# A change to a kernel

A Trainium2 kernel in raw Bass. Each change is traced through the code before it is run; then its result is given, and at the end why.

## The inputs

The reference program's inputs, by name, type and shape:

~~~text
L0_attn_x: float32 [8, 256, 128]
L0_attn_norm_w: float32 [128]
L0_attn_in_proj_w: float32 [772, 128]
L0_attn_conv_w: float32 [256, 4]
L0_attn_conv_b: float32 [256]
L0_attn_A_log: float32 [4]
L0_attn_D: float32 [4]
L0_attn_dt_bias: float32 [4]
L0_attn_out_proj_w: float32 [128, 256]
L0_ffn_norm_gamma: float32 [128]
L0_ffn_slot_norm_gamma: float32 [128]
L0_ffn_slot_embeds: float32 [8, 64, 128]
L0_ffn_w1: float32 [8, 128, 512]
L0_ffn_b1: float32 [8, 512]
L0_ffn_w2: float32 [8, 512, 128]
L0_ffn_b2: float32 [8, 128]
L0_c: float32 [8, 128]
L0_wmod: float32 [128, 768]
~~~

## The kernel

This version passes the check below. Parts that the changes do not touch are left out, as marked.

~~~python
import concourse.bass as bass
from concourse import mybir
from contextlib import ExitStack
def kernel_body(
    nc: bass.Bass,
    x: bass.AP,
    norm_w: bass.AP,
    in_proj_w: bass.AP,
    conv_w: bass.AP,
    conv_b: bass.AP,
    A_log: bass.AP,
    D: bass.AP,
    dt_bias: bass.AP,
    out_proj_w: bass.AP,
    norm_gamma: bass.AP,
    slot_norm_gamma: bass.AP,
    slot_embeds: bass.AP,
    w1: bass.AP,
    b1: bass.AP,
    w2: bass.AP,
    b2: bass.AP,
    c: bass.AP,
    wmod: bass.AP,
    out: bass.AP,
):
    fp32, bf16, fp16 = mybir.dt.float32, mybir.dt.bfloat16, mybir.dt.float16
    ALU = mybir.AluOpType
    ACT = mybir.ActivationFunctionType
    AX = mybir.AxisListType
    B, L, DM = x.shape
    H = A_log.shape[0]
    DI = out_proj_w.shape[1]
    HD = DI // H
    TAPS = conv_w.shape[1]
    E, S, _ = slot_embeds.shape
    HID = w1.shape[2]
    P = 128
    CT = DI // P
    NT = L // P
    SL = E * S
    MT = SL // P
    HC = HID // P
    BP = 2
    TP = BP * NT
    W = BP * L
    LN_EPS, RMS_EPS, NORM_FLOOR = 1e-5, 1e-6, 1e-12
    ROWS = in_proj_w.shape[0]
    ROW_BLOCKS = ROWS // P
    Z0, X0, B0, C0 = 0, DI, 2 * DI, 2 * DI + P
    DT0 = 2 * DI + 2 * P
    ATANH = [1.0, 0.3333333366026371, 0.19999853165964765, 0.14296178997154504, 0.10853287900394966,
             0.1161216461223146]
    PART_ROW = 32
    ctx = ExitStack()
    with ctx:
        def sb(name, shape, dt=fp32):
            return ctx.enter_context(nc.sbuf_tensor(name, shape, dt))
        per_pass = {}
        def sem(name, count=1):
            per_pass[name] = count
            return name, [ctx.enter_context(nc.semaphore(f"{name}_{j}")) for j in range(2)]
        def wait(eng, s, j, it, k=None):
            name, sems = s
            n = per_pass[name]
            eng.wait_ge(sems[j], it * n + (n if k is None else k))
        def wait_before(eng, s, j, it):
            name, sems = s
            if it:
                eng.wait_ge(sems[j], it * per_pass[name])
# ... lines 70 to 100 left out
        RCB = RB2 + E
        RNW = RCB + CT
        RG, RSG = RNW + 1, RNW + 2
        VR = RSG + 1
# ... lines 105 to 116 left out
        def two(name, shape, dt=fp32):
            return [sb(f"{name}{j}", shape, dt) for j in range(2)]
# ... lines 119 to 131 left out
        BT = two("BT", [P, W])
        CTr = two("CTr", [P, W])
        dv = two("dv", [P, 8, TP * H])
        Q = two("Q", [P, TP, P], bf16)
# ... lines 136 to 140 left out
        xn2tok = two("xn2tok", [P, TP, P + 1])
        rshift = two("rshift", [P, NT], bf16)
        cshift = two("cshift", [P, MT], bf16)
        rcs = two("rcs", [P, MT])
        lt_sb = [t[:, 0:NT, :] for t in seg_e]
        e_disp = [t[:, 0:NT, :] for t in seg_m]
        dtx = [t[:, :, :].rearrange("p k t -> p (k t)").rearrange("p (t c) -> p t c", t=TP) for t in xcT]
        xn2T = CTr
        slots = [t[:, :].rearrange("p (m d) -> p m d", m=MT) for t in BT]
        bank = [ctx.enter_context(nc.psum_tensor(f"bank{i}", [P, 512], fp32)) for i in range(8)]
        s_c, s_vec, s_wmod, s_wmod_b, s_w, s_dt, s_wo, s_se, s_small = [
            ctx.enter_context(nc.semaphore(n))
            for n in ("s_c", "s_vec", "s_wmod", "s_wmod_b", "s_w", "s_dt", "s_wo", "s_se", "s_small")]
        s_pool = ctx.enter_context(nc.semaphore("s_pool"))
        s_pe0 = ctx.enter_context(nc.semaphore("s_pe0"))
        s_dve0 = ctx.enter_context(nc.semaphore("s_dve0"))
        s_act0 = ctx.enter_context(nc.semaphore("s_act0"))
        s_ready = ctx.enter_context(nc.semaphore("s_ready"))
        s_mod = ctx.enter_context(nc.semaphore("s_mod"))
        s_eo_ones = ctx.enter_context(nc.semaphore("s_eo_ones"))
# ... lines 161 to 202 left out
        xn2T_done = sem("xn2T_done", 2)
        lt_ps = sem("lt_ps", 4)
        lt_done = sem("lt_done", 4)
        rshift_done = sem("rshift_done", 2)
        ls_ps = sem("ls_ps", 4)
        cshift_done = sem("cshift_done", 2)
# ... lines 209 to 215 left out
        STEPS = {"norm1": 2, "rest": 18}
# ... lines 217 to 227 left out
        s_rows_bc = ctx.enter_context(nc.semaphore("s_rows_bc"))
        eo_sum = ctx.enter_context(nc.semaphore("eo_sum"))
        eo_ps = ctx.enter_context(nc.semaphore("eo_ps"))
        eo_done = ctx.enter_context(nc.semaphore("eo_done"))
# ... lines 232 to 234 left out
        rden_done = ctx.enter_context(nc.semaphore("rden_done"))
        rden = two("rden", [P, NT])
        mod_dram = nc.dram_tensor("mod_dram", (B, 6 * P), fp32, kind="Internal").ap()
        PASSES = B // (2 * BP)
        EARLY = B - BP
# ... lines 240 to 242 left out
        N_VEC, N_SMALL = 16 * 6, 16 * (3 + H)
        POOL_IDENT, POOL_IDENT_B, POOL_ALL = 2, 12, 16
        POOL_SE = POOL_ALL + 2
        PE_C, PE_MOD, PE_W, PE_VEC, PE_ROWS, PE_WO, PE_SE = 1, (2, 5), 3, 4, 6, 7, 8
        DVE_C, DVE_CS, DVE_VEC, DVE_G, DVE_ROWS, DVE_GATED = 1, 3, 4, 5, 6, 10
        ACT_TANH = 1
        ACT_WIN = ACT_TANH + 2
        ACT_SE = ACT_WIN + MT
        ACT_SE_UNIT = ACT_SE + 1
        ACT_SMALL = ACT_SE_UNIT + 1
        ACT_WO = ACT_SMALL + 1
        ACT_SN = ACT_WO + 1
        ACT_RSM = ACT_SN + 1
        def pipeline(eng, visits, once=()):
            todo = sorted([(turns[j + 2 * it], n, j, it) for n, (turns, _) in enumerate(visits)
                           for it in range(PASSES) for j in range(2)]
                          + [(turn, n, None, None) for n, (turn, _) in enumerate(once)])
            for _, n, j, it in todo:
                if j is None:
                    once[n][1]()
                    continue
                visits[n][1](j, it)
        def of_batch(bi):
            return slice(bi * NT, (bi + 1) * NT)
        def tile_cols(t, n=P):
            return slice(t * n, t * n + n)
# ... lines 269 to 273 left out
            def load_x(j, it):
                sp.dma_start(xin[j][:, :, :], x_v[:, bass.ds(it * 2 * TP + j * TP, TP), :]).then_inc(x_in[1][j], 16)
# ... lines 276 to 292 left out
            def load_mods(j, it):
                m0 = 2 if it == 0 else 0
                for bi in range(BP):
                    sp.dma_start(mods_bc[j][:, bi, m0:5, :].rearrange("p m d -> p (m d)"),
                                 mod_dram[bass.ds(it * 2 * BP + (j * BP + bi), 1), m0 * P:5 * P].broadcast_to((P, (5 - m0) * P))
                                 ).then_inc(mods_in[1][j], 16)
# ... lines 299 to 303 left out
            def next_x(j, it):
                if it == 0:
                    return
                wait_before(sp, basis_done, j, it)
                load_x(j, it)
            def next_mods(j, it):
                if it == 0:
                    return
                wait_before(sp, h2_done, j, it)
                load_mods(j, it)
            def send_parts(j, it):
                wait(sp, ksm_done, j, it)
                if j == 1 and it == 0:
                    sp.wait_ge(s_act0, ACT_RSM)
                wait_before(sp, y_ps, j, it)
                sp.dma_start(rsm[j][0:3, :, :], ksm[j][PART_ROW:PART_ROW + 3 * H, :]).then_inc(rsm_in[1][j], 16)
            pipeline(sp, [((4, 3, 2, 5), next_x), ((6, 7, 8, 9), next_mods), ((0, 1, 10, 11), send_parts)])
            def load_w1(j, it):
                sp.dma_start(w1_sb[j][:, :], w1[bass.ds(it * 2 + j, 1), :, :].rearrange("o d h -> d (o h)")
                             ).then_inc(w1_in[1][j], 16)
            def load_w2(j, it):
                sp.dma_start(w2_sb[j][:, :, :],
                             w2[bass.ds(it * 2 + j, 1), :, :].rearrange("o (c p) d -> p (o c) d", p=P)
                             ).then_inc(w2_in[1][j], 16)
# ... lines 328 to 377 left out
            def slot_roots():
                pool.wait_ge(s_act0, ACT_SE)
                nc.gpsimd.tensor_scalar(se_r[:, :], se_ss[:, :], NORM_FLOOR ** 2 / DM, None, ALU.max).then_inc(s_pool, 1)
                pool.wait_ge(s_pool, POOL_ALL + 1)
                nc.gpsimd.tensor_tensor(se_r[:, :], se_r[:, :], neg_half[:, 0:MT], ALU.pow).then_inc(s_pool, 1)
            def inverse_root(kind, done, at, ready, src, k, tiles):
                def visit(j, it):
                    wait(pool, done, j, it, k)
                    nc.gpsimd.tensor_scalar(root[j][:, tiles], src(j)[:, tiles],
                                            (LN_EPS, RMS_EPS, NORM_FLOOR ** 2 / DM)[kind], None,
                                            ALU.max if kind == 2 else ALU.add).then_inc(pool_own[1][j], 1)
                    wait(pool, pool_own, j, it, at)
                    nc.gpsimd.tensor_tensor(root[j][:, tiles], root[j][:, tiles], neg_half[:, tiles], ALU.pow
                                            ).then_inc(ready[1][j], 1)
                return visit
            def var_root(bi):
                return inverse_root(0, var2_done, POOL_VAR + bi, var_root_done, variances, bi + 1, of_batch(bi))
            def ms_root(bi):
                return inverse_root(2, ms2_done, POOL_MS + bi, ms_root_done, mean_squares, bi + 1, of_batch(bi))
            def add_basis(j, it):
                wait(pool, h_done, j, it)
                wait(pool, mods_in, j, it)
                for bi in range(BP):
                    t = slice(bi * NT, (bi + 1) * NT)
                    q = nc.gpsimd.tensor_tensor(basis[j][:, t, :], hh[j][:, t, :],
                                                mods_bc[j][:, bi, 2, :].unsqueeze(1).broadcast_to((P, NT, P)), ALU.mult)
                q.then_inc(pool_own[1][j], 1)
                wait(pool, pool_own, j, it, POOL_BASIS)
                nc.gpsimd.tensor_tensor(basis[j][:, :, :], basis[j][:, :, :], xin[j][:, :, :], ALU.add
                                        ).then_inc(basis_done[1][j], 1)
            variances = lambda j: mv[j][:, :, 1]
            mean_squares = lambda j: ms[j][:, :]
            def gate_weights(j, it):
                if it == 0:
                    pool.wait_ge(s_act0, ACT_WO)
                wait_before(pool, o_ps, j, it)
                for bi in range(BP):
                    q = nc.gpsimd.tensor_tensor(wo_gated[j][:, bi, :, :], woT[:, :, :],
                                                mods_bc[j][:, bi, 2, :].unsqueeze(1).broadcast_to((P, CT, P)), ALU.mult)
                q.then_inc(basis_done[1][j], 1)
# ... lines 418 to 460 left out
        def _(pe):
            def mm(o, lhsT, rhs, start=True, stop=True):
                return nc.tensor.matmul(o, lhsT, rhs, start=start, stop=stop)
# ... lines 464 to 470 left out
            def first_mods(j):
                o = bank[5 + j][:, :].rearrange("p (b m d) -> p b m d", b=BP, m=2)
                for bi in range(BP):
                    b = j * BP + bi
                    nc.tensor.matmul(o[:, bi, :, :].rearrange("p m d -> p (m d)"), cs[:, b:b + 1].broadcast_to((P, P)),
                                     wmod_sb[:, 0:2 * P], start=bi == 0, stop=False, skip_group_check=True)
                nc.tensor.matmul(o[:, :, 1, :], one.broadcast_to((P, P)), one.unsqueeze(1).broadcast_to((P, BP, P)),
                                 start=False, stop=True, skip_group_check=True).then_inc(s_pe0, 1)
# ... lines 479 to 486 left out
            def mod_products():
                pe.wait_ge(s_wmod_b, 16)
                mm(bank[7][0:B, 0:3 * P], cs[:, :], wmod_sb[:, 0:3 * P], stop=False)
                mm(bank[7][0:B, P:2 * P], one.broadcast_to((P, B)), one.broadcast_to((P, P)), start=False)
                mm(bank[4][0:B, 0:3 * P], cs[:, :], wmod_sb[:, 3 * P:6 * P], stop=False)
                mm(bank[4][0:B, P:2 * P], one.broadcast_to((P, B)), one.broadcast_to((P, P)), start=False
                   ).then_inc(s_pe0, 1)
            def t_wo():
                pe.wait_ge(s_dve0, DVE_ROWS)
                pe.wait_ge(s_wo, 16)
                for k in range(CT):
                    q = nc.tensor.transpose(bank[7][:, tile_cols(k)], wo_nat[:, tile_cols(k)], ident[:, :])
                q.then_inc(s_pe0, 1)
            def t_slot_embeds():
                pe.wait_ge(s_act0, ACT_SE_UNIT)
                for m in range(MT):
                    q = nc.tensor.transpose(bank[4][:, tile_cols(m)], se_nat[:, m, :], ident[:, :])
                q.then_inc(s_pe0, 1)
            pe.wait_ge(s_pool, POOL_ALL)
            def t_xn(j, it):
                wait(pe, xn_done, j, it)
                wait_before(pe, comb_done, j, it)
                if j == 1 and it == 0:
                    pe.wait_ge(s_act0, ACT_WO)
                for t in range(TP):
                    q = nc.tensor.transpose(bank[4 * j + 3][:, tile_cols(t)], xntok[j][:, t, 0:P], ident[:, :])
                q.then_inc(xnT_ps[1][j], 1)
            def t_xn2(bi):
                def visit(j, it):
                    wait(pe, xn2_done, j, it, bi + 1)
                    for n in range(NT):
                        q = nc.tensor.transpose(bank[4 * j + bi][:, L + n * P:L + (n + 1) * P],
                                                xn2tok[j][:, bi * NT + n, 0:P], ident[:, :])
                    q.then_inc(xn2T_ps[1][j], 1)
                return visit
# ... lines 522 to 534 left out
            def project2(j, it):
                wait(pe, nabs_done, j, it)
                mm(bank[4 * j + 3][:, :], winT[:, C0:C0 + P], xnT[j][:, :]).then_inc(proj_ps[1][j], 1)
                wait(pe, xbc_done, j, it, 3)
                mm(bank[4 * j + 2][:, :], winT[:, Z0:Z0 + P], xnT[j][:, :]).then_inc(z_ps[1][j], 1)
            def project3(j, it):
                wait(pe, xbc_done, j, it, 4)
                mm(bank[4 * j + 3][:, :], winT[:, Z0 + P:Z0 + 2 * P], xnT[j][:, :]).then_inc(z_ps[1][j], 1)
            def scores(j, it):
                wait(pe, xbc_done, j, it)
                for bi in range(BP):
                    wait(pe, conv_done, j, it, bi + 1)
                    o = bank[4 * j + bi]
                    t0 = bi * L
                    mm(o[:, 0:L], BT[j][:, t0:t0 + P], CTr[j][:, t0:t0 + L])
                    mm(o[:, L:L + P], BT[j][:, t0 + P:t0 + L], CTr[j][:, t0 + P:t0 + L]).then_inc(g_ps[1][j], 1)
            def running_sums(j, it):
                wait(pe, w_done, j, it)
                wait(pe, silu_done, j, it, 1)
                o = bank[4 * j + 2]
                mm(o[:, 0:TP * H], causal[:, :], dv[j][:, WD, :], stop=False)
                w4 = dv[j][:, WD, :].rearrange("p (b n h) -> p b n h", b=BP, n=NT)
                o4 = o[:, 0:TP * H].rearrange("p (b n h) -> p b n h", b=BP, n=NT)
                mm(o4[:, :, 1, :], ones_sq[:, :], w4[:, :, 0, :], start=False).then_inc(cum_ps[1][j], 1)
            def part_rows(j, it):
                wait(pe, parts_done, j, it)
                o = bank[4 * j + 2][:, :].bitcast(bf16)
                for t in range(TP):
                    q = nc.tensor.transpose(o[:, tile_cols(t)], Q[j][:, t, :], ident_b[:, :])
                q.then_inc(parts_ps[1][j], 1)
            def t_xh(j, it):
                for bi in range(BP):
                    wait(pe, g_done, j, it, bi + 1)
                    wait(pe, silu_done, j, it, 4)
                    for n in range(NT):
                        for k in range(CT):
                            t = bi * NT + n
                            q = nc.tensor.transpose(bank[4 * j + bi][:, tile_cols(n * CT + k)],
                                                    xhT[j][:, k, tile_cols(t)], ident[:, :])
                    q.then_inc(xht_ps[1][j], 1)
            def segment(f):
                def visit(j, it):
                    bi, g = divmod(f, 3)
                    o = bank[4 * j + 2 + f % 2]
                    if f == 0:
                        wait(pe, ksm_done, j, it)
                        wait(pe, rsm_in, j, it)
                    if f == 1:
                        wait(pe, silu_done, j, it, 2)
                    if f >= 2:
                        wait(pe, seg_done, j, it, f - 1)
                    if g < 2:
                        mm(o[:, :], ksm[j][:, bi * L:bi * L + P],
                           rsm[j][:, 2 * g:2 * g + 2, bi * L:(bi + 1) * L], stop=False)
                        mm(o[:, :].rearrange("p (h t) -> p h t", h=2)[:, :, 0:P], ident_b[:, :],
                           future[:, :].unsqueeze(1).broadcast_to((P, 2, P)), start=False).then_inc(seg_ps[1][j], 1)
                    else:
                        mm(o[:, :], ksm[j][:, bi * L + P:bi * L + L],
                           rsm[j][:, :, bi * L + P:(bi + 1) * L], stop=False)
                        mm(o[:, :].rearrange("p (h t) -> p h t", h=H), ident_b[:, :],
                           future[:, :].unsqueeze(1).broadcast_to((P, H, P)), start=False).then_inc(seg_ps[1][j], 1)
                return visit
            def y_of(bi):
                def visit(j, it):
                    wait(pe, dtx_done, j, it, bi + 1)
                    if it == 0:
                        pe.wait_ge(s_act0, ACT_SMALL)
                    for k in range(CT):
                        nc.tensor.matmul(bank[4 * j + bi][:, k * L:(k + 1) * L], diag_d[:, k, :],
                                         xhT[j][:, k, bi * L:(bi + 1) * L], start=k == 0, stop=False,
                                         skip_group_check=True)
                    wait(pe, m_done, j, it, 3 * bi + 3)
                    for g in range(NT):
                        for h in range(H):
                            o = bank[4 * j + bi][(h % 2) * HD:(h % 2 + 1) * HD, (h // 2) * L:(h // 2 + 1) * L]
                            if g == 0:
                                s = seg_m[j][:, h // 2, (h % 2) * L:(h % 2 + 1) * L]
                            else:
                                o, s = o[:, P:L], seg_m[j][:, 2, tile_cols(h)]
                            q = nc.tensor.matmul(o, dtx[j][:, bi * NT + g, h * HD:(h + 1) * HD], s, start=False,
                                                 stop=g == NT - 1, skip_group_check=True)
                    q.then_inc(y_ps[1][j], 1)
                return visit
            def project_out(bi):
                def visit(j, it):
                    wait(pe, yg_done, j, it, bi + 1)
                    wait(pe, basis_done, j, it)
                    for n in range(NT):
                        t = bi * NT + n
                        for k in range(CT):
                            q = mm(bank[4 * j + bi][:, tile_cols(n)], xhT[j][:, k, tile_cols(t)], wo_gated[j][:, bi, k, :],
                                   start=k == 0, stop=k == CT - 1)
                    q.then_inc(o_ps[1][j], 1)
                return visit
            def by_token(j, bi, n):
                return bank[4 * j + (2, 0)[bi] + n]
            def by_slot(j, bi, n):
                return bank[4 * j + (0, 2)[bi] + n]
            def logits(bi):
                def visit(j, it):
                    wait(pe, xn2T_done, j, it, bi + 1)
                    if bi:
                        wait(pe, comb_done, j, it, 2)
                    else:
                        wait(pe, seg_done, j, it)
                    for n in range(NT):
                        mm(by_token(j, bi, n)[:, :], xn2T[j][:, tile_cols(bi * NT + n)],
                           snT[:, :]).then_inc(lt_ps[1][j], 1)
                return visit
            def t_logits(bi):
                def visit(j, it):
                    if bi:
                        wait(pe, slotsT_done, j, it, bi)
                    else:
                        wait(pe, xn2T_done, j, it, 2)
                    wait(pe, lt_done, j, it, 2 * bi + 2)
                    for m in range(MT):
                        o = by_slot(j, bi, m // 2)
                        for n in range(NT):
                            at = (m % 2) * L + n * P
                            q = nc.tensor.matmul(o[:, at:at + P], lt_sb[j][:, n, tile_cols(m)], ident[:, :],
                                                 is_transpose=True, start=at == 0, stop=at == 512 - P,
                                                 skip_group_check=True)
                        if m % 2:
                            q.then_inc(ls_ps[1][j], 1)
                return visit
            def shifts(bi):
                def visit(j, it):
                    wait(pe, rshift_done, j, it, bi + 1)
                    wait(pe, cshift_done, j, it, bi + 1)
                    for n in range(NT):
                        for m in range(MT):
                            q = nc.tensor.matmul(by_token(j, bi, n)[:, tile_cols(m)],
                                                 cshift[j][:, m:m + 1].broadcast_to((P, P)), neg_ident[:, :],
                                                 start=False, stop=True, skip_group_check=True)
                        q.then_inc(shift_ps[1][j], 1)
                    for m2 in range(2):
                        for n in range(NT):
                            q = nc.tensor.matmul(by_slot(j, bi, m2)[:, :].rearrange("p (m t) -> p m t", m=2)[:, :, tile_cols(n)],
                                                 rshift[j][:, n:n + 1].broadcast_to((P, P)),
                                                 neg_ident[:, :].unsqueeze(1).broadcast_to((P, 2, P)),
                                                 start=False, stop=True, skip_group_check=True)
                        q.then_inc(shift_ps[1][j], 1)
                return visit
            def fill_slots(bi):
                def visit(j, it):
                    wait(pe, disp_done, j, it, 2 * bi + 2)
                    for m in range(MT):
                        o = by_token(j, bi, m // 2)[:, (m % 2) * (P + 1):(m % 2 + 1) * (P + 1)]
                        for n in range(NT):
                            q = mm(o, e_disp[j][:, n, tile_cols(m)], xn2tok[j][:, bi * NT + n, :],
                                   start=n == 0, stop=n == NT - 1)
                        if m % 2:
                            q.then_inc(slots_ps[1][j], 1)
                return visit
            def t_slots(bi):
                def visit(j, it):
                    wait(pe, slots_done, j, it, bi + 1)
                    wait(pe, comb_done, j, it, 2 * bi + 2)
                    for m in range(MT):
                        q = nc.tensor.transpose(bank[4 * j + 2][:, tile_cols(m)], slots[j][:, m, :], ident[:, :])
                    q.then_inc(slotsT_ps[1][j], 1)
                return visit
# ... lines 698 to 710 left out
            def early_hidden():
                wait(pe, slotsT_done, 0, PASSES - 1)
                wait(pe, slotsT_done, 1, 0)
                wait(pe, w1_in, 0, 0)
                for k in range(HC):
                    nc.tensor.matmul(bank[k][:, 0:EARLY * S], w1_sb[0][:, tile_cols(k)],
                                     slotsT[:, 0, 0:EARLY, :].rearrange("p b s -> p (b s)"),
                                     start=True, stop=False, skip_group_check=True)
# ... lines 719 to 722 left out
            def hidden(it):
                for j in range(2):
                    wait(pe, w1_in, j, it)
                    b0 = EARLY if it == 0 and j == 0 else 0
                    for k in range(HC):
                        if j == 0:
                            wait_before(pe, gelu_done, 1, it)
                        else:
                            wait(pe, gelu_done, 0, it, k + 1)
                        nc.tensor.matmul(bank[k][:, b0 * S:], w1_sb[j][:, tile_cols(k)],
                                         slotsT[:, it * 2 + j, b0:, :].rearrange("p b s -> p (b s)"),
                                         start=b0 == 0, stop=True, skip_group_check=True).then_inc(hid_ps[1][j], 1)
# ... lines 735 to 755 left out
            def combine(b):
                j, it = b % 2, b // 2
                for n in range(NT):
                    for m in range(MT):
                        q = mm(bank[2 * j + n][:, 0:P + 1], combT[:, b, m, tile_cols(n)], eo[:, b, m, :],
                               start=m == 0, stop=m == MT - 1)
                    q.then_inc(comb_out_ps[1][j], 1)
# ... lines 763 to 769 left out
        def _(act):
            A = nc.scalar.activation
# ... lines 772 to 786 left out
            def rsm_rows(j):
                act.wait_ge(s_pool, POOL_ALL)
                return A(rsm[j][:, :, :], blk[:, 1, :].unsqueeze(2).broadcast_to((P, H, W)), ACT.Copy)
            rsm_rows(0)
            def slot_squares():
                act.wait_ge(s_se, 16)
                for m in range(MT):
                    A(se_sq[:, :], se_nat[:, m, :], ACT.Square, scale=float(DM) ** -0.5,
                      accum_out=se_ss[:, m:m + 1]).then_inc(s_act0, 1)
                    act.wait_ge(s_act0, ACT_SE - MT + m + 1)
            def scale_win():
                act.wait_ge(s_dve0, DVE_VEC)
                act.wait_ge(s_pe0, PE_W)
                w = vecT[:, RNW:RNW + 1]
                A(winT[:, 0:512], bank[1][:, :], ACT.Identity, scale=w).then_inc(s_act0, 1)
                A(winT[:, 512:ROWS], bank[2][:, 0:ROWS - 512], ACT.Identity, scale=w).then_inc(s_act0, 1)
            def unit_slots():
                act.wait_ge(s_pool, POOL_SE)
                for m in range(MT):
                    q = A(se_nat[:, m, :], se_nat[:, m, :], ACT.Identity, scale=se_r[:, m:m + 1])
                q.then_inc(s_act0, 1)
            def copy_wo():
                act.wait_ge(s_pe0, PE_WO)
                A(woT[:, :, :], bank[7][:, 0:CT * P].rearrange("p (k d) -> p k d", k=CT), ACT.Copy).then_inc(s_act0, 1)
            def copy_sn():
                act.wait_ge(s_dve0, DVE_G)
                act.wait_ge(s_pe0, PE_SE)
                A(snT[:, :], bank[4][:, :], ACT.Identity, scale=g_all[:, :]).then_inc(s_act0, 1)
            def small_rows():
                act.wait_ge(s_small, N_SMALL)
                A(expA_t[:, :], expA_row[:, :], ACT.Exp)
                for k in range(CT):
                    q = A(diag_d[:, k, :], ident[:, :], ACT.Identity, scale=d_col[:, k:k + 1])
                q.then_inc(s_act0, 1)
            def mods(j, it, bi):
                return bass.ds(it * 2 * BP + j * BP + bi, 1)
            def squares(j, unused, tiles):
                for t in tiles:
                    q = A(unused[:, t, 0:P], hh[j][:, t, :], ACT.Square, scale=float(DM) ** -0.5,
                          accum_out=ms[j][:, t:t + 1])
                return q
            def mean_squares1(j, it):
                wait(act, h_done, j, it)
                squares(j, xntok[j], range(TP)).then_inc(ms_done[1][j], 1)
            def mean_squares2(bi):
                def visit(j, it):
                    wait(act, h2_done, j, it, bi + 1)
                    squares(j, xn2tok[j], range(bi * NT, (bi + 1) * NT)).then_inc(ms2_done[1][j], 1)
                return visit
            def copy_xnT(j, it):
                wait(act, xnT_ps, j, it)
                A(xnT[j][:, :], bank[4 * j + 3][:, :], ACT.Copy).then_inc(xnT_done[1][j], 1)
            def copy_xn2T(bi):
                def visit(j, it):
                    wait(act, xn2T_ps, j, it, bi + 1)
                    A(xn2T[j][:, bi * L:(bi + 1) * L], bank[4 * j + bi][:, L:2 * L], ACT.Copy
                      ).then_inc(xn2T_done[1][j], 1)
                return visit
            def first_tap(j, it):
                for k in range(CT):
                    wait(act, proj_ps, j, it, k + 2)
                    A(xcT[j][:, k, :], bank[4 * j + k][:, :], ACT.Identity, bias=vecT[:, RCB + k:RCB + k + 1],
                      scale=convw[:, k, TAPS - 1:TAPS]).then_inc(xbc_done[1][j], 1)
                wait(act, proj_ps, j, it, 4)
                A(BT[j][:, :], bank[4 * j + 2][:, :], ACT.Copy).then_inc(xbc_done[1][j], 1)
            def exp_dt(j, it):
                wait(act, nabs_done, j, it)
                A(dv[j][:, EDT, :], dv[j][:, NABS, :], ACT.Exp).then_inc(edt_done[1][j], 1)
            def copy_c(j, it):
                wait(act, proj_ps, j, it, 5)
                A(CTr[j][:, :], bank[4 * j + 3][:, :], ACT.Copy).then_inc(xbc_done[1][j], 1)
            def silu_z(k):
                def visit(j, it):
                    wait(act, z_ps, j, it, k + 1)
                    A(zsT[j][:, k, :], bank[4 * j + 2 + k][:, :], ACT.Silu).then_inc(silu_done[1][j], 1)
                return visit
            def silu_x(k):
                def visit(j, it):
                    wait(act, conv_done, j, it, k + 1)
                    A(xhT[j][:, k, :], xcT[j][:, k, :], ACT.Silu).then_inc(silu_done[1][j], 1)
                return visit
            def copy_scores(j, it):
                for bi in range(BP):
                    wait(act, g_ps, j, it, bi + 1)
                    A(gm[j][:, bi, :, :].rearrange("p n t -> p (n t)"), bank[4 * j + bi][:, 0:3 * P], ACT.Copy
                      ).then_inc(g_done[1][j], 1)
            def copy_parts(j, it):
                wait(act, parts_ps, j, it)
                A(ksm[j][:, :], bank[4 * j + 2][:, :].bitcast(bf16)[:, 0:W], ACT.Copy).then_inc(ksm_done[1][j], 1)
            def decay(f):
                def visit(j, it):
                    wait(act, seg_ps, j, it, f + 1)
                    if f >= 3:
                        wait(act, m_done, j, it, f - 2)
                    A(seg_e[j][:, f % 3, :], bank[4 * j + 2 + f % 2][:, :], ACT.Exp).then_inc(seg_done[1][j], 1)
                return visit
            def copy_logits(bi):
                def visit(j, it):
                    for n in range(NT):
                        wait(act, lt_ps, j, it, 2 * bi + n + 1)
                        A(lt_sb[j][:, n, :], bank[4 * j + (2, 0)[bi] + n][:, :], ACT.Copy).then_inc(lt_done[1][j], 1)
                return visit
            def exps(bi):
                def visit(j, it):
                    for n in range(NT):
                        wait(act, shift_ps, j, it, 4 * bi + n + 1)
                        A(e_disp[j][:, n, :], bank[4 * j + (2, 0)[bi] + n][:, :], ACT.Exp).then_inc(disp_done[1][j], 1)
                    for m2 in range(2):
                        wait(act, shift_ps, j, it, 4 * bi + NT + m2 + 1)
                        A(combT[:, mods(j, it, bi), 2 * m2:2 * m2 + 2, :].rearrange("p b m t -> p (b m t)"),
                          bank[4 * j + (0, 2)[bi] + m2][:, :], ACT.Exp).then_inc(comb_done[1][j], 1)
                return visit
            def copy_slotsT(bi):
                def visit(j, it):
                    wait(act, slotsT_ps, j, it, bi + 1)
                    A(slotsT[:, :, mods(j, it, bi), :].rearrange("p e b s -> p e (b s)"),
                      bank[4 * j + 2][:, :].rearrange("p (e s) -> p e s", e=E),
                      ACT.Identity, scale=vecT[:, RG:RG + 1]).then_inc(slotsT_done[1][j], 1)
                return visit
# ... lines 906 to 918 left out
            def gelus(it):
                for j in range(2):
                    for k in range(HC):
                        wait(act, hid_ps, j, it, k + 1)
                        if it:
                            act.wait_ge(eo_ps, 2 * it)
                        A(act_h[j][k // 2][:, k % 2, :], bank[k][:, :], ACT.Gelu,
                          bias=vecT[:, bass.ds(it * 2 * HC + (RB1 + j * HC + k), 1)]).then_inc(gelu_done[1][j], 1)
# ... lines 927 to 929 left out
        def _(dve):
            V = nc.vector
            n0 = [0]
            def step0(q):
                n0[0] += 1
                q.then_inc(s_dve0, 1)
                dve.wait_ge(s_dve0, n0[0])
            dve.wait_ge(s_pe0, PE_C)
            step0(V.tensor_copy(cT[:, :], bank[0][:, P:P + B]))
            assert n0[0] == DVE_C
            dve.wait_ge(s_act0, ACT_TANH)
            step0(V.scalar_tensor_tensor(cs[:, :], cs_t[:, :], 1.0, cT[:, :], ALU.add, ALU.mult))
            step0(V.tensor_scalar(cs[:, :], cs[:, :], 0.5, None, ALU.mult))
            assert n0[0] == DVE_CS
            done = [{own_norm1[0]: 0, own_rest[0]: 0} for _ in range(2)]
            def step(j, it, q, own=own_rest):
                name, sems = own
                done[j][name] = done[j][name] % per_pass[name] + 1
                q.then_inc(sems[j], 1)
                wait(dve, own, j, it, done[j][name])
            def x1_tile(j, it, t, n=1):
                return x1tok[:, bass.ds(it * 2 * TP + (j * TP + t), n), :]
            def layer_input(layer, j, it, t):
                if layer == 0:
                    return xin[j][:, t, :]
                return x1_tile(j, it, t).rearrange("p t d -> p (t d)")
            def statistics_of(j, it, layer, tiles, own, done_signal):
                for t in tiles:
                    q = V.bn_stats(bst[j][:, t, :], layer_input(layer, j, it, t))
                step(j, it, q, own)
                for t in tiles:
                    q = V.bn_aggr(mv[j][:, t, :], bst[j][:, t, :])
                q.then_inc(done_signal[1][j], 1)
            def statistics1(j, it):
                wait(dve, x_in, j, it)
                statistics_of(j, it, 0, range(TP), own_norm1, var_done)
            def statistics2(bi):
                def visit(j, it):
                    statistics_of(j, it, 1, range(bi * NT, (bi + 1) * NT), own_rest, var2_done)
                    wait(dve, var2_done, j, it, bi + 1)
                    wait(dve, mods_in, j, it)
                    centre(j, it, 1, [bi], own_rest)
                return visit
            def vectors():
                dve.wait_ge(s_pe0, PE_VEC)
                step0(V.tensor_copy(vecT[:, :], bank[0][:, 0:VR]))
                assert n0[0] == DVE_VEC
                step0(V.tensor_tensor(g_all[:, :], vecT[:, RG:RG + 1], vecT[:, RSG:RSG + 1], ALU.mult))
                assert n0[0] == DVE_G
            def gate_of(g, sg):
                step0(V.tensor_scalar(sg, g, 0.0, 2.0, ALU.is_ge, ALU.mult))
                V.tensor_scalar(sg, sg, 1.0, None, ALU.subtract)
                step0(V.scalar_tensor_tensor(g, g, -1.0, g, ALU.mult, ALU.max))
                step0(V.tensor_scalar(g, g, 0.25, None, ALU.max))
                step0(V.tensor_tensor(g, g, sg, ALU.mult))
            def rows_of_mods():
                dve.wait_ge(s_pe0, PE_ROWS)
                for g, o in ((0, bank[7]), (1, bank[4])):
                    q = V.tensor_copy(mod_rows[:, 3 * g:3 * g + 3, :], o[0:B, 0:3 * P].rearrange("b (m d) -> b m d", m=3))
                step0(q)
                assert n0[0] == DVE_ROWS
                gate_of(mod_rows[:, 2:6:3, :], sgn_r[:, :, :])
                assert n0[0] == DVE_GATED
            def small_vectors():
                dve.wait_ge(s_small, N_SMALL)
                dve.wait_ge(s_pool, POOL_ALL)
            def mod_of(j, it, bi, m):
                if it == 0 and m < 2:
                    return bank[5 + j][:, (2 * bi + m) * P:(2 * bi + m + 1) * P]
                return mods_bc[j][:, bi, m, :]
            def centre(j, it, layer, batches, own):
                for bi in batches:
                    for t in range(bi * NT, (bi + 1) * NT):
                        q = V.scalar_tensor_tensor(hh[j][:, t, :], layer_input(layer, j, it, t), mv[j][:, t, 0:1],
                                                   mod_of(j, it, bi, 3 * layer + 1), ALU.subtract, ALU.mult)
                step(j, it, q, own)
            def modulation(j, it, layer, batches):
                for bi in batches:
                    for t in range(bi * NT, (bi + 1) * NT):
                        q = V.scalar_tensor_tensor(hh[j][:, t, :], hh[j][:, t, :], root[j][:, t:t + 1],
                                                   mod_of(j, it, bi, 3 * layer), ALU.mult, ALU.add)
                return q
            def centre1(j, it):
                if it:
                    wait(dve, mods_in, j, it)
                else:
                    dve.wait_ge(s_pe0, PE_MOD[j])
                wait(dve, var_done, j, it)
                centre(j, it, 0, range(BP), own_norm1)
            def modulate1(j, it):
                wait(dve, root_done, j, it, 1)
                modulation(j, it, 0, range(BP)).then_inc(h_done[1][j], 1)
            def modulate2(bi):
                def visit(j, it):
                    wait(dve, var_root_done, j, it, bi + 1)
                    modulation(j, it, 1, [bi]).then_inc(h2_done[1][j], 1)
                return visit
            def unit1(j, it):
                wait(dve, root_done, j, it, 2)
                V.tensor_tensor(xntok[j][:, :, :], hh[j][:, :, :], root[j][:, :].unsqueeze(2).broadcast_to((P, TP, P)),
                                ALU.mult).then_inc(xn_done[1][j], 1)
            def unit2(bi):
                def visit(j, it):
                    wait(dve, ms_root_done, j, it, bi + 1)
                    V.tensor_tensor(xn2tok[j][:, of_batch(bi), 0:P], hh[j][:, of_batch(bi), :],
                                    root[j][:, of_batch(bi)].unsqueeze(2).broadcast_to((P, NT, P)), ALU.mult
                                    ).then_inc(xn2_done[1][j], 1)
                return visit
            def dt_in(j, it):
                wait(dve, proj_ps, j, it, 1)
                d = dv[j]
                step(j, it, V.tensor_tensor(d[:, VV, :].rearrange("p (t h) -> p t h", h=H),
                                            bank[4 * j + 3][:, 0:TP * H].rearrange("p (t h) -> p t h", h=H),
                                            dtb_row[:, :].unsqueeze(1).broadcast_to((P, TP, H)), ALU.add))
                V.scalar_tensor_tensor(d[:, NABS, :], d[:, VV, :], -1.0, d[:, VV, :], ALU.mult, ALU.min
                                       ).then_inc(nabs_done[1][j], 1)
            def softplus_steps(j, it):
                wait(dve, edt_done, j, it)
                d = dv[j]
                yield V.tensor_scalar(d[:, U, :], d[:, EDT, :], 2.0, None, ALU.add)
                V.reciprocal(d[:, U, :], d[:, U, :]).then_inc(rec_done[1][j], 1)
            def conv_steps(j, it):
                for k in range(CT):
                    wait(dve, xbc_done, j, it, k + 1)
                    acc = xcT[j][:, k, :].rearrange("p (b t) -> p b t", b=BP)
                    src = bank[4 * j + k][:, :].rearrange("p (b t) -> p b t", b=BP)
                    for back in range(1, TAPS):
                        q = V.scalar_tensor_tensor(acc[:, :, back:L], src[:, :, 0:L - back],
                                                   convw[:, k, TAPS - 1 - back:TAPS - back],
                                                   acc[:, :, back:L], ALU.mult, ALU.add)
                        if back < TAPS - 1:
                            yield q
                    q.then_inc(conv_done[1][j], 1)
                    yield None
            def conv_and_softplus(j, it):
                name, sems = own_rest
                chains, last = [conv_steps(j, it), softplus_steps(j, it)], [0, 0]
                while any(chains):
                    for n in range(2):
                        if chains[n] is None:
                            continue
                        if last[n]:
                            wait(dve, own_rest, j, it, last[n])
                        last[n] = 0
                        try:
                            q = next(chains[n])
                        except StopIteration:
                            chains[n] = None
                            continue
                        if q is not None:
                            done[j][name] = done[j][name] % per_pass[name] + 1
                            last[n] = done[j][name]
                            q.then_inc(sems[j], 1)
            def parts(j, it):
                wait(dve, cum_ps, j, it)
                cum = bank[4 * j + 2][:, 0:TP * H].rearrange("p (t h) -> p t h", h=H)
                r = dv[j][:, PP, :].rearrange("p (t h) -> p t h", h=H)
                def part(i):
                    return Q[j][:, :, PART_ROW + i * H:PART_ROW + (i + 1) * H]
                step(j, it, V.tensor_copy(part(0), cum))
                step(j, it, V.tensor_tensor(r, cum, part(0), ALU.subtract))
                step(j, it, V.tensor_copy(part(1), r))
                step(j, it, V.tensor_tensor(r, r, part(1), ALU.subtract))
                V.tensor_copy(part(2), r).then_inc(parts_done[1][j], 1)
            def dt_times_x(j, it):
                for bi in range(BP):
                    wait(dve, xht_ps, j, it, bi + 1)
                    V.tensor_tensor(
                        dtx[j][:, bi * NT:(bi + 1) * NT, :].rearrange("p t (h d) -> p (t h) d", h=H),
                        bank[4 * j + bi][:, :].rearrange("p (g d) -> p g d", d=HD),
                        dv[j][:, DTH, bi * NT * H:(bi + 1) * NT * H].unsqueeze(2).broadcast_to((P, NT * H, HD)),
                        ALU.mult).then_inc(dtx_done[1][j], 1)
            def weigh(f):
                def visit(j, it):
                    bi, g = divmod(f, 3)
                    wait(dve, seg_done, j, it, f + 1)
                    if f >= 3:
                        wait(dve, y_ps, j, it, 1)
                    if g < 2:
                        n, s = 2, gm[j][:, bi, 0:2, :].rearrange("p n t -> p (n t)")
                    else:
                        n, s = H, gm[j][:, bi, 2, :]
                    w = 512 // n
                    V.tensor_tensor(seg_m[j][:, g, :].rearrange("p (h t) -> p h t", h=n),
                                    seg_e[j][:, g, :].rearrange("p (h t) -> p h t", h=n),
                                    s.unsqueeze(1).broadcast_to((P, n, w)), ALU.mult).then_inc(m_done[1][j], 1)
                return visit
            def gate(bi):
                def visit(j, it):
                    wait(dve, y_ps, j, it, bi + 1)
                    v = (slice(None), slice(None), slice(bi * L, (bi + 1) * L))
                    V.tensor_tensor(xhT[j][v], bank[4 * j + bi][:, :].rearrange("p (k t) -> p k t", k=CT), zsT[j][v],
                                    ALU.mult).then_inc(yg_done[1][j], 1)
                return visit
            def x1(bi):
                def visit(j, it):
                    wait(dve, basis_done, j, it, 1)
                    wait(dve, o_ps, j, it, bi + 1)
                    step(j, it, V.tensor_tensor(x1_tile(j, it, bi * NT, NT),
                                                bank[4 * j + bi][:, 0:L].rearrange("p (t d) -> p t d", t=NT),
                                                basis[j][:, of_batch(bi), :], ALU.add))
                return visit
            def token_max(bi):
                def visit(j, it):
                    wait(dve, lt_done, j, it, 2 * bi + 2)
                    with nc.allow_low_precision("the shift of a softmax"):
                        V.reduce_max(rshift[j][:, :], lt_sb[j][:, :, :], AX.X).then_inc(rshift_done[1][j], 1)
                return visit
            def slot_max(bi):
                def visit(j, it):
                    for m2 in range(2):
                        wait(dve, ls_ps, j, it, 2 * bi + m2 + 1)
                        with nc.allow_low_precision("the shift of a softmax"):
                            q = V.reduce_max(cshift[j][:, 2 * m2:2 * m2 + 2],
                                             bank[4 * j + (0, 2)[bi] + m2][:, :].rearrange("p (m t) -> p m t", m=2), AX.X)
                    q.then_inc(cshift_done[1][j], 1)
                return visit
            def norm_slots(bi):
                def visit(j, it):
                    ps = [bank[4 * j + (2, 0)[bi] + m2][:, 0:2 * (P + 1)].rearrange("p (m d) -> p m d", m=2) for m2 in range(2)]
                    for m2 in range(2):
                        wait(dve, slots_ps, j, it, 2 * bi + m2 + 1)
                        q = V.reciprocal(rcs[j][:, 2 * m2:2 * m2 + 2], ps[m2][:, :, P])
                    step(j, it, q)
                    for m2 in range(2):
                        q = V.tensor_tensor(slots[j][:, 2 * m2:2 * m2 + 2, :], ps[m2][:, :, 0:P],
                                            rcs[j][:, 2 * m2:2 * m2 + 2].unsqueeze(2).broadcast_to((P, 2, P)), ALU.mult)
                    q.then_inc(slots_done[1][j], 1)
                return visit
            visits = [((0, 4, 52, 57), statistics1), ((1, 5, 54, 59), centre1), ((2, 8, 58, 61), modulate1),
                      ((6, 11, 66, 68), unit1), ((10, 13, 71, 73), dt_in), ((12, 14, 72, 74), conv_and_softplus),
                      ((15, 16, 75, 77), parts), ((17, 21, 76, 81), dt_times_x), ((18, 24, 78, 84), weigh(0)),
                      ((19, 25, 79, 85), weigh(1)), ((20, 26, 80, 86), weigh(2)), ((22, 31, 82, 91), gate(0)),
                      ((23, 32, 83, 92), weigh(3)), ((27, 33, 87, 94), weigh(4)), ((28, 35, 88, 95), weigh(5)),
                      ((29, 37, 89, 96), x1(0)), ((30, 38, 90, 98), statistics2(0)),
                      ((34, 41, 93, 101), modulate2(0)), ((36, 42, 97, 102), gate(1)), ((39, 45, 99, 105), x1(1)),
                      ((40, 46, 100, 106), statistics2(1)), ((43, 48, 103, 108), modulate2(1)),
                      ((44, 50, 104, 109), unit2(0)), ((47, 53, 107, 111), unit2(1)),
                      ((49, 55, 110, 113), token_max(0)), ((51, 56, 112, 114), slot_max(0)),
                      ((60, 62, 115, 117), norm_slots(0)), ((63, 65, 116, 119), token_max(1)),
                      ((64, 67, 118, 120), slot_max(1)), ((69, 70, 121, 122), norm_slots(1))]
            pipeline(dve, visits, once=[(3, vectors), (7, rows_of_mods), (9, small_vectors)])
            dve.wait_ge(s_rows_bc, 48)
            for it in range(E // 2):
                for g in range(2):
                    dve.wait_ge(eo_ps, 2 * it + g + 1)
                    o = eo[:, 4 * g:4 * g + 4, it, 0:P]
                    V.tensor_tensor(o, bank[4 + 2 * (it % 2) + g][:, :].rearrange("p (b d) -> p b d", d=P),
                                    b2_bc[:, it, :].unsqueeze(1).broadcast_to((P, 4, P)), ALU.add).then_inc(eo_sum, 1)
                    dve.wait_ge(eo_sum, 2 * it + g + 1)
                    V.tensor_tensor(o, o, gate_bc[:, 4 * g:4 * g + 4, :], ALU.mult).then_inc(eo_done, 1)
            for it in range(B // 2):
                for j in range(2):
                    for n in range(NT):
                        t = (it * 2 + j) * NT + n
                        wait(dve, comb_out_ps, j, it, n + 1)
                        ps = bank[2 * j + n]
                        V.reciprocal(rden[j][:, n:n + 1], ps[:, P:P + 1]).then_inc(rden_done, 1)
                        dve.wait_ge(rden_done, t + 1)
                        V.scalar_tensor_tensor(x1tok[:, t, :], ps[:, 0:P], rden[j][:, n:n + 1],
                                               x1tok[:, t, :], ALU.mult, ALU.add).then_inc(y_out[1][j], 1)
_INS = ["L0_attn_x", "L0_attn_norm_w", "L0_attn_in_proj_w", "L0_attn_conv_w", "L0_attn_conv_b", "L0_attn_A_log",
        "L0_attn_D", "L0_attn_dt_bias", "L0_attn_out_proj_w", "L0_ffn_norm_gamma", "L0_ffn_slot_norm_gamma",
        "L0_ffn_slot_embeds", "L0_ffn_w1", "L0_ffn_b1", "L0_ffn_w2", "L0_ffn_b2", "L0_c", "L0_wmod"]
def kernel(**inputs):
    import numpy as _np
    import concourse.bacc as _bacc
    from concourse import mybir as _mybir
    from concourse.bass_utils import run_bass_kernel_spmd as _run
    nc = _bacc.Bacc("TRN2", target_bir_lowering=False, num_devices=1)
    arrays, args = {}, []
    for name in _INS:
        a = _np.ascontiguousarray(inputs[name])
        arrays[f"in_{name}_dram"] = a
        args.append(nc.dram_tensor(f"in_{name}_dram", a.shape, _mybir.dt.from_np(a.dtype), kind="ExternalInput").ap())
    shape = inputs["L0_attn_x"].shape
    args.append(nc.dram_tensor("out_0_dram", shape, _mybir.dt.float32, kind="ExternalOutput").ap())
    kernel_body(nc, *args)
    r = _run(nc, [arrays], core_ids=[0])
    return r.results[0]["out_0_dram"]
~~~

## The check

Each version is built for the chip and then run in the instruction-level simulator with its race detector on. The run must end, and the outputs must be finite and agree with the reference within bounds. A version can fail by a data race, a semaphore race, a deadlock, NaN or inf, wrong values, a read of memory that it has not written, or a refusal by the build. The simulator fills memory that was never written with NaN and refuses most reads of bytes that still belong to an earlier tile.

## Change 1, to the kernel above

~~~diff
--- before.py
+++ after.py
@@ -1131,9 +1131,11 @@
                 return visit
             def token_max(bi):
                 def visit(j, it):
-                    wait(dve, lt_done, j, it, 2 * bi + 2)
-                    with nc.allow_low_precision("the shift of a softmax"):
-                        V.reduce_max(rshift[j][:, :], lt_sb[j][:, :, :], AX.X).then_inc(rshift_done[1][j], 1)
+                    for n in range(NT):
+                        wait(dve, lt_done, j, it, 2 * bi + n + 1)
+                        with nc.allow_low_precision("the shift of a softmax"):
+                            q = V.reduce_max(rshift[j][:, n:n + 1], lt_sb[j][:, n, :], AX.X)
+                    q.then_inc(rshift_done[1][j], 1)
                 return visit
             def slot_max(bi):
                 def visit(j, it):
~~~

### Trace

1. The diff has one hunk, in `token_max`.
   - Before, one wait on `lt_done` at `2 * bi + 2` guarded one `reduce_max` from `lt_sb[j][:, :, :]` to `rshift[j][:, :]`, with the increment of `rshift_done`.
   - After, for each n in 0..NT-1 there is a wait at `2 * bi + n + 1` and a `reduce_max` from `lt_sb[j][:, n, :]` to `rshift[j][:, n:n + 1]`. After the loop, `q.then_inc(rshift_done[1][j], 1)` runs once.
   - No PSUM bank and no allocation changes.

2. Shapes. The bank slices with `(m % 2) * L + n * P` against a limit of `512 - P` give L=256, so NT=2, and MT=4 with 512 slots. `lt_sb[j]` is `t[:, 0:NT, :]`, and `[:, n, :]` is the same slice that `copy_logits` writes. Reducing [P,512] over X gives one value per partition, and `rshift[j][:, n:n + 1]` is [P,1]. Together the two trips write columns 0 and 1, all of `rshift`. Is the bf16 output at a 2-byte offset legal for n=1? It is SBUF, and the Trainium skill's SBUF page lets a bf16 operand start at any multiple of 2 bytes. Both reductions stand inside `allow_low_precision`. The values are the same maxima as before.

3. Wait values. `lt_done` has 4 increments per pass. `copy_logits(bi)` on the scalar engine makes them: n=0 brings the count to it*4+2*bi+1, n=1 to it*4+2*bi+2.
   - it=0, bi=0: waits 1, 2.
   - it=0, bi=1: waits 3, 4.
   - it=1, bi=0: waits 5, 6.
   - it=1, bi=1 (last): waits 7, 8.

   Could the wait at 1 be met by an increment other than n=0's? Each `lt_done[j]` has increments only from `copy_logits`, on one strict FIFO queue, and each is attached to the copy that wrote slice n. Value 1 therefore means slice 0 is written. The scalar engine may still be writing `lt_sb[j][:, 1, :]` while the first reduction reads slice 0. Those bytes are disjoint, and the second reduction waits for them.

4. Earlier write of `rshift`. The first reduction now starts one copy sooner. Can `shifts` still be reading the old column 0?
   - For bi=1, `lt_done` 3 needs `lt_ps` 3, and `logits(1)` begins with `wait(pe, comb_done, j, it, 2)`. `comb_done` 2 comes from `exps(0)` after it waited for `shift_ps` up to 4, the last of the `shifts(0)` groups that read `rshift`. The read is over.
   - For bi=0 in the next pass, `lt_ps` 5 comes from a matmul issued on the tensor queue after the previous pass's `shifts(1)`. The skill's tensor page states that matmuls complete in program order. The earlier reads are also over through `disp_done` and `slots_ps`, which the vector engine waited for in `norm_slots(1)`.

   Closed by the `comb_done` wait and by matmul order.

5. Completion count of `rshift_done`. It has 2 per pass, one from each bi. The increment stands outside the n loop, so it is still one per visit, and `shifts(bi)` waits at bi+1. Does that increment cover the first reduction, which carries none? Both are on the vector engine. The Trainium skill's vector page says that a next op does not start until the pipe empties, though this is not a visibility fence for a same-engine read. Here no vector instruction reads column 0; the reader is the tensor engine, behind the completion of the later reduction. The second reduction neither reads nor overwrites column 0, so no same-engine read-after-write is added.

6. Reuse of `lt_sb` after the reads. `copy_logits(1)` rewrites slice 0 only after `lt_ps` 3, hence after `comb_done` 2, hence after `shifts(0)`, which had `wait(pe, rshift_done, j, it, bi + 1)`. That wait stands behind both reductions. `decay` of the next pass writes `seg_e` after `seg_ps`, whose matmul follows `shifts(1)` in the tensor queue, and that had waited for `rshift_done` 2. Both reads are covered.

7. Deadlock. The new first wait is weaker than the old one, and the second equals the old one. Nothing the scalar engine needs for its n=1 copy depends on the first reduction: it waits for `lt_ps`, which `logits` raises without any wait inside its n loop. No cycle appears. `slot_max` follows or precedes as before in the `visits` turns.

8. Neighbours. The added reduction has a single SBUF input, so the two-input quadrant rule does not apply. No own-step semaphore is touched, so `done` and `STEPS` "rest": 18 keep their counts.

9. Weighing. No fault was found. The riskiest new access is the early write of `rshift[j][:, 0:1]` at `lt_done` 2*bi+1; for bi=1, `wait(pe, comb_done, j, it, 2)` in `logits` closes it. Next is the uncounted first reduction, which the later reduction's increment covers on the in-order vector queue. The forecast is that the version passes.

Verdict before the run: it passes the check (chance of passing: 95 in 100).

### Result

The version passed the check.

## Why change 1 passed

A near version failed with a data race:

~~~text
PsumBankConflict: PSUM bank conflict (core 0): Activation READ(bank2) and the earlier DVE READ(bank2) both use PSUM bank 2, partitions 0-31, and nothing orders them: the earlier instruction is DVE instruction #135 and engine Activation is only synchronized with DVE instructions through #124.
Prior Instruction I-2447 : DVE TensorReduce wait:S[lt_ps_0]>=1 out=[dt.bfloat16@rshift0_set:[[2, 128], [1, 1]]] in=[dt.float32@bank2_set:[[512, 128], [1, 512]]] op=AluOpType.max axis=AxisListType.X 
[cut]
~~~

From that version to this one:

~~~diff
--- before.py
+++ after.py
@@ -1133,7 +1133,7 @@
                 def visit(j, it):
                     for n in range(NT):
-                        wait(dve, lt_ps, j, it, 2 * bi + n + 1)
+                        wait(dve, lt_done, j, it, 2 * bi + n + 1)
                         with nc.allow_low_precision("the shift of a softmax"):
-                            q = V.reduce_max(rshift[j][:, n:n + 1], bank[4 * j + (2, 0)[bi] + n][:, :], AX.X)
+                            q = V.reduce_max(rshift[j][:, n:n + 1], lt_sb[j][:, n, :], AX.X)
                     q.then_inc(rshift_done[1][j], 1)
                 return visit
~~~

The easiest place to break is which memory each split reduction reads and which counter it waits for. Here trip n waits on `lt_done` at `2 * bi + n + 1` and reads `lt_sb[j][:, n, :]`. The `copy_logits` activation that wrote that slice carries that increment, so the data has landed. The copy for n=1 may still run, but it writes other bytes.

The near version instead waited on `lt_ps` and read `bank[4 * j + (2, 0)[bi] + n]`. Its message shows the DVE TensorReduce with `S[lt_ps_0]>=1` on bank2, which is j=0, bi=0, n=0. The Activation reader is not printed in full. It is likely the `copy_logits` read of the same bank, released by the same `lt_ps` value. Nothing ordered those two reads. The message gives the checker's rule, and the PSUM page agrees: ScalarE and VectorE on one bank and quadrant collide, reads against reads included. Reading the SBUF copy removes the vector engine's PSUM access here.

The writes of `rshift` stay safe. `logits(1)` waits for `comb_done` 2, which follows `shift_ps` 4, the end of `shifts(0)`. The single `rshift_done` increment sits on the last reduction and keeps two per pass. The simulator pass settles nothing about the chip, which was not run.

The trace in hindsight. The forecast was right. Step 3 decided it, by pairing each `lt_done` value with its own slice.

Step 4 is false in "through `disp_done` and `slots_ps`, which the vector engine waited for in `norm_slots(1)`": of the two, `norm_slots` waits only for `slots_ps`, and `fill_slots` on the tensor engine waits for `disp_done`. Nor does `disp_done` cover the reads of `rshift`: `exps` raises it after the first NT values of `shift_ps`, whose matmuls read `cshift`. The matmuls that read `rshift` come later in the same `shifts` visit, and `comb_done` follows them.

Step 5 is false where it takes "a next op does not start until the pipe empties" as unqualified; the page adds that a next op that is not held starts earlier.

The next-pass parts of steps 4 and 6 rest on the tensor engine's visit order, which is left out. For step 6 the printed turns close it: `parts` at 75 and 77 follows `token_max(1)` at 63 and 65. For step 4 the printed code closes it too: `fill_slots(1)` waits for `disp_done`, which needs `shifts(1)`, so it stands behind that whole visit in the tensor queue, and `norm_slots(1)` at 69 and 70 waits for its `slots_ps` before `token_max(0)` at 110 and 113.

The pass shows the checker accepts one increment for both reductions.

To carry over. When a reduction is split to start on partial results, match each wait value to the increment of the instruction that wrote that slice. If the source is a PSUM bank, check also that another engine released by the same semaphore value does not read that bank.
